# A change to a kernel

A Trainium2 kernel in raw Bass. Each change is traced through the code before it is run; then its result is given, and at the end why.

## The inputs

From the reference program:

~~~python
kernel_name = 'mk_adaln_d2_jaxref_r8_8cc295'
~~~

The reference program's inputs, by name, type and shape:

~~~text
L0_attn_x: float32 [8, 512, 128]
L0_attn_W_qkv_v: float32 [32, 128]
L0_attn_W_qkv_u: float32 [384, 32]
L0_attn_W_o_v: float32 [32, 128]
L0_attn_W_o_u: float32 [128, 32]
L0_ffn_w_gate: float32 [352, 128]
L0_ffn_w_up: float32 [352, 128]
L0_ffn_w_down: float32 [128, 352]
L0_c: float32 [8, 128]
L0_wmod: float32 [128, 768]
L1_attn_Wq: float32 [128, 1024]
L1_attn_Wk: float32 [128, 1024]
L1_attn_Wv: float32 [128, 1024]
L1_attn_Wo: float32 [1024, 128]
L1_attn_Kq: float32 [16, 64, 64]
L1_attn_Kk: float32 [16, 64, 64]
L1_ffn_Wg: float32 [128, 8]
L1_ffn_W11: float32 [8, 128, 256]
L1_ffn_W12: float32 [8, 128, 256]
L1_ffn_W2: float32 [8, 256, 128]
L1_c: float32 [8, 128]
L1_wmod: float32 [128, 768]
~~~

## The kernel

This version passes the check below. Parts that the changes do not touch are left out, as marked.

~~~python
import numpy as np
import concourse.bass as bass
from concourse import mybir
from concourse.alu_op_type import AluOpType as ALU
from contextlib import ExitStack
F32 = mybir.dt.float32
BF16 = mybir.dt.bfloat16
I32 = mybir.dt.int32
U32 = mybir.dt.uint32
ACT = mybir.ActivationFunctionType
AX = mybir.AxisListType
P = 128
B, T, C = 8, 512, 128
NT = T // P
H0, D0, R0 = 16, 8, 32
NG = H0 // 4
UNITS = NG * NT
# ... lines 18 to 20 left out
H1, D1, F1 = 16, 64, 128
VW = D1 + 1
I1, E1 = 256, 8
EPS_LN, EPS_F, EPS_K, EPS_Q = 1e-5, 1e-12, 1e-8, 1e-12
# ... lines 25 to 30 stand in the diff
    g0_ready s1_ps s1_red nm_ready nmT_ps s2_ps exp_done pv_done ot_ready oT_ps y_ready yT_ps yT_ready
    u2_ps u2_ready at_ps
    var_f rstd_f hq_ready hqT_ps hqT_ready gu_ps sg_ready hh_ready hq2_ready hdT_ps hdT_ready dn_ps dn_added
    cols_a var_a rstd_a xn_a hT_ps_a hT_a g1_ready f_ps d_ready e_ready r_ready n_ready feat_ready v_ready
    tq_ps tq_ready tk_ps tk_ready a_ps am_ready o_ps kv_ps yl_ready kvs_ready wt_ps wt_ready wo_ps wo_added
    cols_m var_m rstd_m xn_m hT_ps_m hT_m lg_ps lm_ready le_ready gv_ps sm_ready fu_ready ex_ps ex_read
# ... lines 37 to 88 stand in the diff
        do("out0", l0, l1 is not None)
def ffn_phase(do, m, f, q):
    if m is not None:
        do("norm_m", m)
    if f is not None:
        do("norm_f", f)
    if m is not None:
        do("turn_m", m)
    if f is not None:
        do("quant_x", f)
    if m is not None:
        do("router", m)
# ... lines 101 to 108 left out
        if f is not None and e in (1, 3):
            do("quant_h", f, e // 2)
        if f is not None and e in (2, 4):
# ... lines 112 to 115 left out
        if f is not None and e in (5, 6):
# ... lines 117 to 120 left out
def whole(round_end, do, loop):
# ... lines 122 to 127 left out
        attention_phase(do, b, b + 1)
        ffn_phase(do, b, b + 1, b + 2)
        round_end(b + 3, True)
# ... lines 131 to 141 stand in the diff
        def sb(name, shape, dt=F32):
            return ctx.enter_context(nc.sbuf_tensor(name, shape, dt))
        def dram(name, shape, dt=F32):
            return nc.dram_tensor(name, shape, dt, kind="Internal").ap()
        def sem(name):
            return ctx.enter_context(nc.semaphore(name))
        S = {name: sem(name) for name in WITHIN}
# ... lines 149 to 154 left out
        mod_rows, mod_out, mod_cols, dve_step = sem("mod_rows"), sem("mod_out"), sem("mod_cols"), S["dve_step"]
        bank = [ctx.enter_context(nc.psum_tensor(f"bank{i}", [P, 512], F32)) for i in range(8)]
        ident, identb = sb("ident", [P, P]), sb("identb", [P, P], BF16)
# ... lines 158 to 162 left out
        hTa = sb("hTa", [P, T])
# ... lines 164 to 171 left out
        QS, KS = sb("QS", [P, H0, T], BF16), sb("KS", [P, H0, T], BF16)
        VA = sb("VA", [P, NT, H0, 32])
        NM, NMB, NMT = sb("NM", [P, NT * H0]), sb("NMB", [P, 2 * NT * H0], BF16), sb("NMT", [P, P], BF16)
        OT = sb("OT", [P, T])
        den = sb("den", [P, NT, 4])
        Y = sb("Y", [P, NT, C])
        amax, scale, inv = sb("amax", [P, 44]), sb("scale", [P, 44]), sb("inv", [P, 44])
        wqf, wkf, wv1 = sb("wqf", [P, H1 * D1]), sb("wkf", [P, H1 * D1]), sb("wv1", [P, H1 * D1])
# ... lines 180 to 184 left out
        fsum, frec = sb("fsum", [P, 2, 16]), sb("frec", [P, 2, 16])
        VB = sb("VB", [P, 2, H1, VW])
        KVS = sb("KVS", [P, H1, VW])
        z1 = sb("z1", [P, 4])
# ... lines 189 to 192 left out
        arena = sb("arena", [P, 18432])
        QF = arena[:, 0:4096].rearrange("p (b h f) -> p b h f", b=2, h=H1)
        KF = arena[:, 4096:8192].rearrange("p (b h f) -> p b h f", b=2, h=H1)
# ... lines 196 to 198 left out
        YL = arena[:, 11264:13312].rearrange("p (b h d) -> p b h d", b=2, h=H1)
        YLT = arena[:, 13312:14336].rearrange("p (c t) -> p c t", c=8)
        PT = arena[:, 14336:18432].rearrange("p (b j t) -> p b j t", b=2, j=4)
# ... lines 202 to 256 left out
        turns += [(raw[:, h * D1:(h + 1) * D1], rawT[:, s, h], P, D1)
                  for s, raw in enumerate((raw_q, raw_k)) for h in range(H1)]
        NPLAIN = len(turns)
# ... lines 260 to 267 stand in the diff
                sp.dma_start(dst, src).then_inc(w_in, 16)
            sp.wait_ge(mod_rows, 12)
            sp.dma_start(mod_d, modr[:, :, :]).then_inc(mod_out, 16)
# ... lines 271 to 273 left out
            def mod_row(n, l):
                return mod_d.rearrange("b k c -> b (k c)")[n if isinstance(n, slice) else bass.ds(n, 1),
                                                           6 * C * l:6 * C * (l + 1)].broadcast_to([P, 6 * C])
# ... lines 277 to 281 left out
            def split(n, beside):
# ... lines 283 to 285 left out
                sp.dma_start(QS[MROW:MROW + 2, :, :].rearrange("p h t -> p (h t)"),
                             QS[64:66, :, :].rearrange("p h t -> p (h t)")).then_inc(S["stack_in"], 16)
                wait_run("parts_out", n, 32)
                for s, (stack, copies) in enumerate(((QS, COPIES_Q), (KS, COPIES_K))):
                    for r, part in enumerate(copies):
                        sp.dma_start(stack[D0 * r:D0 * (r + 1), :, :],
                                     parts_d[s, part].rearrange("h d t -> d h t")).then_inc(S["stack_in"], 16)
            def gates0(n):
                sp.wait_ge(rounds_done, n + 1)
                sp.dma_start(rows0[:, :, :].rearrange("p k c -> p (k c)"), mod_row(n, 0)).then_inc(S["rows0_in"], 16)
            def gates1(n):
                sp.wait_ge(rounds_done, n + 2)
                sp.dma_start(rows1[:, :, :].rearrange("p k c -> p (k c)"), mod_row(n, 1)).then_inc(S["rows1_in"], 16)
            def maxima_turn(n):
# ... lines 300 to 302 left out
                for i in range(NT):
                    sp.dma_start(QS[MROW:MROW + 2, :, i * P:(i + 1) * P], nm_d[:, i]).then_inc(S["nm_in"], 16)
# ... lines 305 to 307 left out
            own = dict(load_q=load_q, split=split, gates0=gates0, gates1=gates1, maxima_turn=maxima_turn, finish=finish)
# ... lines 309 to 312 left out
        def _(pool):
            done = [0]
            def step(ins):
                done[0] += 1
                ins.then_inc(pool_step, 1)
                pool.wait_ge(pool_step, done[0])
# ... lines 319 to 323 left out
            step(nc.gpsimd.affine_select(out=ident[:, :], in_=ident[:, :], compare_op=ALU.not_equal, fill=1.0,
# ... lines 325 to 327 left out
            nc.gpsimd.tensor_copy(identb[:, :], ident[:, :]).then_inc(consts, 1)
            pool.wait_ge(consts, 8)
            def wait(name, k):
                pool.wait_ge(S[name], k)
            def wait_run(name, n, k):
                pool.wait_ge(S[name], n * PER[name] + k)
            def power(kind):
                def run(n, *beside):
# ... lines 336 to 351 stand in the diff
            whole(round_end, lambda name, *k: own[name](*k) if name in own else None, pool.Fori(0, B - 1))
        @block.scalar
        def _(act):
            act.wait_ge(w_in, 16 * len(loads))
            nc.scalar.activation(raw_c, raw_c, ACT.Silu).then_inc(silu_c, 1)
            for n, (src, dst, k, m) in enumerate(turns):
                act.wait_ge(set_ps, n + 1)
                nc.scalar.copy(dst, bank[n % 8][0:m, 0:k]).then_inc(set_ev, 1)
            n = len(turns)
            for w in (wqf, wkf):
                for g in range(2):
                    act.wait_ge(set_ps, n + 1)
                    nc.scalar.copy(w[:, g * 512:(g + 1) * 512], bank[n % 8][:, :]).then_inc(set_ev, 1)
                    n += 1
            def wait(name, k):
                act.wait_ge(S[name], k)
            def wait_run(name, n, k):
                act.wait_ge(S[name], n * PER[name] + k)
            def modulated(kind, dst, src, c, s):
                def run(n, *beside):
                    wait(f"cols_{kind}", 1)
                    wait(f"hT_ps_{kind}", 1)
                    nc.scalar.activation(dst, src, ACT.Identity, scale=cols[kind][:, c:c + 1],
                                         bias=cols[kind][:, s:s + 1]).then_inc(S[f"hT_{kind}"], 1)
                return run
            def low_rank(n, beside):
                wait("u_ps", 1)
                nc.scalar.copy(uT, bank[7][0:R0, :]).then_inc(S["u_ready"], 1)
            def qkv(n, beside):
                for s in range(2):
                    wait("qk_ps", s + 1)
                    nc.scalar.copy(parts[:, 3 * s, :], bank[5 + s][:, :]).then_inc(S["hi_ready"], 1)
# ... lines 384 to 399 stand in the diff
                wait("u2_ps", 1)
                nc.scalar.copy(U2, bank[6][0:R0, :]).then_inc(S["u2_ready"], 1)
            def quant_x(n):
                wait("hqT_ps", 1)
                nc.scalar.copy(hqT, bank[7][:, :]).then_inc(S["hqT_ready"], 1)
            def gate_up(n, i):
# ... lines 406 to 409 left out
            def down(n, j, beside):
                wait("hdT_ps", j + 1)
                if j >= 2:
# ... lines 413 to 428 stand in the diff
            def turn_k(n, k):
                wait("tk_ps", k + 1)
                nc.scalar.copy(TK[:, k % 2], bank[1][:, :].rearrange("p (h t) -> p h t", h=4)).then_inc(S["tk_ready"], 1)
            def project(n, i):
                for r in range(2):
                    wait("wt_ps", 2 * i + r + 1)
                    nc.scalar.copy(YLT[:, 4 * r:4 * r + 4, :], bank[1][:, :].rearrange("p (k t) -> p k t", k=4)).then_inc(S["wt_ready"], 1)
            def router(n):
                wait("lm_ready", 1)
                nc.scalar.activation(lg[:, :, :], lg[:, :, :], ACT.Exp).then_inc(S["le_ready"], 1)
            def gate_value(n, u):
                wait("gv_ps", u + 1)
                if u >= 2:
                    wait("fu_ready", u - 1)
                nc.scalar.activation(SGM[:, u % 2, :], bank[2 * (u % 2)][:, :], ACT.Silu).then_inc(S["sm_ready"], 1)
# ... lines 444 to 458 stand in the diff
                return steps[0]
            def step(ins):
                dve.wait_ge(dve_step, mark(ins))
            def wait(name, k):
                dve.wait_ge(S[name], k)
            def wait_run(name, n, k):
                dve.wait_ge(S[name], n * PER[name] + k)
            def quantize(src, dst, n, nb, scratch):
                qv, qc, qt = (t[0:n, 0:nb * BLK].rearrange("p (b k) -> p b k", k=BLK) for t in scratch)
                wide = lambda t: t[0:n, 0:nb].unsqueeze(2).broadcast_to([n, nb, BLK])
# ... lines 469 to 478 left out
            nc.vector.memset(QS[32:64, :, :], 0.0).then_inc(consts, 1)
            nc.vector.memset(QS[64:128, :, :], 0.0).then_inc(consts, 1)
            nc.vector.memset(KS[32:64, :, :], 1.0).then_inc(consts, 1)
            nc.vector.memset(KS[64:128, :, :], 0.0).then_inc(consts, 1)
            nc.vector.memset(VB[:, :, :, :], 1.0).then_inc(consts, 1)
# ... lines 484 to 486 left out
            nc.vector.memset(VA[:, :, :, D0:D0 + 1], 1.0).then_inc(consts, 1)
# ... lines 488 to 494 left out
            for l in range(2):
                dve.wait_ge(set_ps, last + 3 * l + 2)
                for j in range(6):
                    src = bank[2 * l + j // 4][0:B, (j % 4) * C:(j % 4 + 1) * C]
                    dst = modr[:, 6 * l + j, :]
                    if j in (GA, GB):
# ... lines 501 to 504 left out
                        nc.vector.scalar_tensor_tensor(dst, dst, 0.25, sgn, ALU.max, ALU.mult).then_inc(mod_rows, 1)
                        dve.wait_ge(mod_rows, 6 * l + j + 1)
                    else:
                        nc.vector.tensor_scalar(dst, src, 1.0 if j in (CA, CB) else 0.0, None, ALU.add).then_inc(mod_rows, 1)
                dve.wait_ge(set_ps, last + 3 * l + 3)
                pc = bank[4 + l][:, 0:6 * B].rearrange("p (j b) -> p j b", j=6)
                for j in range(6):
                    nc.vector.tensor_scalar(modT[:, 0:B, 6 * l + j], pc[:, j, :], 1.0 if j in (CA, CB) else 0.0, None,
                                            ALU.add).then_inc(mod_cols, 1)
            dve.wait_ge(mod_cols, 12)
            dve.wait_ge(consts, 8)
            def normed(kind, x, dst, n):
                if kind != "f":
                    nc.vector.tensor_copy(cols[kind][:, :], modT[:, bass.ds(n, 1), :].rearrange("p o k -> p (o k)")).then_inc(S[f"cols_{kind}"], 1)
                for i in range(NT):
                    m = mark(nc.vector.bn_stats(stats[kind][:, i, :], x[:, i, :]))
                dve.wait_ge(dve_step, m)
                for i in range(NT):
                    m = mark(nc.vector.bn_aggr(mv[kind][:, i, :], stats[kind][:, i, :]))
                dve.wait_ge(dve_step, m)
                nc.vector.tensor_scalar(var[kind][:, :], mv[kind][:, :, 1], EPS_LN, None, ALU.add).then_inc(S[f"var_{kind}"], 1)
            def scaled(kind, x, dst, n):
                wait(f"rstd_{kind}", 1)
                for i in range(NT):
                    ins = nc.vector.tensor_scalar(dst[:, i, :], x[:, i, :], mv[kind][:, i, 0:1], rstd[kind][:, i:i + 1],
                                                  ALU.subtract, ALU.mult)
                    if kind != "f":
                        ins.then_inc(S[f"xn_{kind}"], 1)
                    else:
                        m = mark(ins)
                if kind == "f":
                    dve.wait_ge(dve_step, m)
            wide = lambda rows, r, n, k: rows[0:n, r, :].unsqueeze(1).broadcast_to([n, k, C])
            def norm_q(n, beside):
                wait_run("x_in", n, 16)
                normed("q", xin, xn[:, 0], n)
            def turn_q0(n, beside):
                scaled("q", xin, xn[:, 0], n)
            def split(n, beside):
# ... lines 544 to 551 left out
                nc.vector.tensor_copy(VA[:, :, :, 0:D0], bank[7][:, :].rearrange("p (i h d) -> p i h d", i=NT, h=H0)).then_inc(S["v0_ready"], 1)
            def gates0(n):
                wait_run("rows0_in", n, 16)
# ... lines 555 to 585 stand in the diff
                wait("at_ps", 1)
                nc.vector.tensor_tensor(xb0[:, :, :], xin[:, :, :], bank[7][:, :].rearrange("p (i c) -> p i c", i=NT),
                                        ALU.add).then_inc(S["x_used"], 1)
            def norm_f(n):
                wait_run("x_used", n, 1)
                normed("f", xb0, xn[:, 1], n)
            def quant_x(n):
                scaled("f", xb0, xn[:, 1], n)
                step(nc.vector.tensor_tensor(h2, xn[:, 1], wide(rows0, CB, P, NT), ALU.mult))
                step(nc.vector.tensor_tensor(h2, h2, wide(rows0, SB_, P, NT), ALU.add))
                quantize(h2.rearrange("p i (b k) -> p (i b) k", k=BLK),
                         hq.rearrange("p i (b k) -> p (i b) k", k=BLK), P, 32, quant_ffn).then_inc(S["hq_ready"], 1)
            def gate_up(n, i):
                wait("sg_ready", i + 1)
                nc.vector.tensor_tensor(hh[:, i % 2, :], sg[:, i % 2, :], bank[6][:, 0:I0], ALU.mult).then_inc(S["hh_ready"], 1)
            def quant_h(n, pair):
# ... lines 602 to 606 left out
            def down(n, j, beside):
                wait("dn_ps", j + 1)
                nc.vector.tensor_tensor(xb0[:, j, :], xb0[:, j, :], bank[7][:, 384:512], ALU.add).then_inc(S["dn_added"], 1)
            def norm_a(n):
                wait("dn_added", NT)
                normed("a", xb0, xn[:, 1], n)
            def turn_a(n):
                scaled("a", xb0, xn[:, 1], n)
# ... lines 615 to 626 stand in the diff
                nc.vector.tensor_tensor(F[:, :, D1:F1], w(fmin), f, ALU.subtract).then_inc(S["d_ready"], 1)
            def f_sum(n, u):
# ... lines 629 to 650 stand in the diff
                                        causal[:, :].unsqueeze(1).broadcast_to([P, 4, P]), ALU.mult).then_inc(S["am_ready"], 1)
            def attend(n, k):
# ... lines 653 to 662 stand in the diff
                if i == 0:
# ... lines 664 to 669 stand in the diff
            def norm_m(n):
                wait("wo_added", NT)
                normed("m", xb1, xn[:, 0], n)
            def turn_m(n):
                scaled("m", xb1, xn[:, 0], n)
            def router(n):
                w8 = lambda t: t.unsqueeze(2).broadcast_to([P, NT, E1])
                wait("lg_ps", 1)
                logits = bank[0][:, 0:NT * E1].rearrange("p (i e) -> p i e", i=NT)
                step(nc.vector.tensor_reduce(lmx[:, :], logits, AX.X, ALU.max))
# ... lines 680 to 686 left out
                dve.wait_ge(dve_step, m)
                for i in range(NT):
                    m = mark(nc.vector.max_index(topi[:, i, :], top[:, i, :], lg[:, i, :]))
                dve.wait_ge(dve_step, m)
# ... lines 691 to 700 left out
            def gate_value(n, u):
# ... lines 702 to 705 left out
                nc.vector.tensor_tensor(FU[:, e % 2, k, :], SGM[:, u % 2, :], bank[2 * (u % 2) + 1][:, :],
                                        ALU.mult).then_inc(S["fu_ready"], 1)
            def expert_out(n, e):
# ... lines 709 to 713 left out
                for i in range(NT):
# ... lines 715 to 717 left out
                    else:
                        ins = nc.vector.scalar_tensor_tensor(acc[:, i, :], o, wgt[:, i, e:e + 1], acc[:, i, :], ALU.mult, ALU.add)
                ins.then_inc(S["ex_read"], 1)
            def finish(n):
                wait("ex_read", E1)
                step(nc.vector.tensor_tensor(acc[:, :, :], acc[:, :, :], wide(rows1, GB, P, NT), ALU.mult))
                nc.vector.tensor_tensor(acc[:, :, :], xb1[:, :, :], acc[:, :, :], ALU.add).then_inc(S["out_ready"], 1)
            def round_end(n, ffn):
                step(nc.vector.memset(lmx[:, :], 0.0))
                dve.wait_ge(S["arrived"], 3)
                dve.sem_clear(cleared)
# ... lines 729 to 738 stand in the diff
        def _(pe):
            def mm(o, l, r, start=True, stop=True):
                return nc.tensor.matmul(o, l, r, start=start, stop=stop)
# ... lines 742 to 744 left out
            for n, (src, dst, k, m) in enumerate(turns):
# ... lines 746 to 749 left out
                nc.tensor.transpose(bank[n % 8][0:m, 0:k], src, ident[0:k, 0:k]).then_inc(set_ps, 1)
# ... lines 751 to 759 left out
            for l in range(2):
                for part, (lo, hi) in enumerate(((0, 512), (512, 768))):
                    mm(bank[2 * l + part][0:B, 0:hi - lo], cT[:, l], raw_mod[:, l, lo:hi]).then_inc(set_ps, 1)
# ... lines 763 to 767 left out
            def wait(name, k):
                pe.wait_ge(S[name], k)
            def wait_run(name, n, k):
                pe.wait_ge(S[name], n * PER[name] + k)
            def turned(kind, n, src, dst):
                for i in range(NT):
                    wait(f"xn_{kind}", i + 1)
                    ins = nc.tensor.transpose(dst[:, i * P:(i + 1) * P], src[:, i, :], ident[:, :])
                ins.then_inc(S[f"hT_ps_{kind}"], 1)
            def turn_q0(n, beside):
# ... lines 778 to 780 left out
            def low_rank(n, beside):
                wait("hT_q", 1)
                mm(bank[7][0:R0, :], wvT[:, :], hTq).then_inc(S["u_ps"], 1)
            def qkv(n, beside):
# ... lines 785 to 788 left out
                for s in range(2):
                    mm(bank[5 + s][:, :], wuT[:, s * C:(s + 1) * C], uT).then_inc(S["qk_ps"], 1)
# ... lines 791 to 804 stand in the diff
            def ring(n, item):
                at = RING.index(item)
                if at >= 2:
# ... lines 808 to 837 stand in the diff
                    ins = nc.tensor.transpose(bank[5][:, i * P:(i + 1) * P], Y[:, i, :], ident[:, :])
                ins.then_inc(S["yT_ps"], 1)
                wait("yT_ready", 1)
                mm(bank[6][0:R0, :], wovT[:, :], YT).then_inc(S["u2_ps"], 1)
                wait("u2_ready", 1)
                wait("g0_ready", 1)
                for i in range(NT):
                    ins = mm(bank[7][:, i * C:(i + 1) * C], U2[:, i * P:(i + 1) * P], wou_g[:, :])
                ins.then_inc(S["at_ps"], 1)
            def quant_x(n):
# ... lines 848 to 851 left out
            def gate_up(n, i):
# ... lines 853 to 857 left out
                mm(bank[6][:, 0:I0], hqT[:, i * P:(i + 1) * P], wupT[:, :]).then_inc(S["gu_ps"], 1)
            def down(n, j, beside):
# ... lines 860 to 864 left out
                for k, (o, w) in enumerate(IC):
                    ins = nc.tensor.transpose(bank[7][0:w, k * P:(k + 1) * P], hq2[:, j % 2, o:o + w], ident[:, :])
                ins.then_inc(S["hdT_ps"], 1)
                wait("hdT_ready", j + 1)
                for k, (o, w) in enumerate(IC):
                    ins = mm(bank[7][:, 384:512], hdT[0:w, j % 2, k, :], wdT_g[0:w, k, :], k == 0, k == 2)
                ins.then_inc(S["dn_ps"], 1)
            def turn_a(n):
# ... lines 873 to 887 stand in the diff
                return ins
            def turn_q(n, k):
                i, g = k // 4, k % 4
                if k >= 1:
# ... lines 892 to 903 stand in the diff
                for j in range(4):
                    ins = mm(bank[2][:, j * P:(j + 1) * P], TK[:, k % 2, j, :], TQ[:, k % 2, j, :])
                ins.then_inc(S["a_ps"], 1)
# ... lines 907 to 913 stand in the diff
                    wait("kvs_ready", k - 3)
                for j in range(4):
                    h = 4 * g + j
                    o = bank[3][:, j * VW:(j + 1) * VW]
                    ins = mm(o, AM[:, k % 2, j, :], VB[:, i % 2, h, :], True, i == 0)
                    if i >= 1:
                        ins = mm(o, TQ[:, k % 2, j, :], KVS[:, h, :], False, True)
# ... lines 921 to 929 left out
            def project(n, i):
                k = 4 * i + 4
                wait("yl_ready", k)
                wait("tk_ready", min(k + 2, STEPS))
# ... lines 934 to 942 left out
                wait("kvs_ready", min(k + 1, STEPS))
# ... lines 944 to 948 left out
            def turn_m(n):
                turned("m", n, xn[:, 0], bank[4])
            def router(n):
# ... lines 952 to 955 left out
            def gate_value(n, u):
# ... lines 957 to 961 left out
                mm(bank[2 * (u % 2)][:, :], w11[:, e, k * P:(k + 1) * P], hTm)
                mm(bank[2 * (u % 2) + 1][:, :], w12[:, e, k * P:(k + 1) * P], hTm).then_inc(S["gv_ps"], 1)
            def expert_out(n, e):
# ... lines 965 to 967 left out
                for i in range(NT):
                    for k in range(2):
# ... lines 970 to 977 stand in the diff
                wait("v0_ready", 1)
                if ffn:
# ... lines 980 to 982 left out
            whole(round_end, lambda name, *k: own[name](*k) if name in own else None, pe.Fori(0, B - 1))
# ... lines 984 to 999 left out
~~~

## The check

Each version is built for the chip and then run in the instruction-level simulator with its race detector on. The run must end, and the outputs must be finite and agree with the reference within bounds. A version can fail by a data race, a semaphore race, a deadlock, NaN or inf, wrong values, a read of memory that it has not written, or a refusal by the build. The simulator fills memory that was never written with NaN and refuses most reads of bytes that still belong to an earlier tile.

## Change 1, to the kernel above

~~~diff
--- before.py
+++ after.py
@@ -25,6 +25,7 @@
 SA, CA, GA, SB_, CB, GB = range(6)
 COPIES_Q, COPIES_K = (0, 0, 1, 1, 0, 2), (0, 1, 0, 1, 2, 0)
 MROW = len(COPIES_Q) * D0
+GAP = 8
 STEPS = NT * 4
 WITHIN = """
     cols_q var_q rstd_q xn_q hT_ps_q hT_q u_ps u_ready qk_ps hi_ready v0_ps v0_ready
@@ -37,52 +38,73 @@
     dve_step arrived""".split()
 PER = dict(x_in=16, split_ready=2, parts_out=32, stack_in=16 * 13, rows0_in=16, rows1_in=16, nmT_ready=1, nm_out=16,
            nm_in=16 * NT, x_used=1, out_ready=1, out_stored=16)
+def layer0_tiles(do, n):
+    for t in range(4 * H0 + 2):
+        if t < 4 * H0:
+            do("s1", n, t)
+        if t >= 2:
+            do("s1_max", n, t - 2)
+        yield
+    do("maxima_turn", n)
+    for _ in range(GAP):
+        yield
+    for k in range(4 * UNITS + 4):
+        m, j = k // 4, k % 4
+        if j == 3 and m % 4 == 0 and m > 0:
+            do("group", n, m // 4 - 1)
+        if m < UNITS:
+            do("s2", n, k)
+        if j == 1 and m > 0:
+            do("pv", n, m - 1)
+        yield
 def attention_phase(do, l1, l0):
     if l0 is not None:
         do("gates0", l0)
+    tiles = layer0_tiles(do, l0) if l0 is not None else iter(())
     if l1 is not None:
         do("gates1", l1)
-    for U in range(6):
-        if l1 is not None:
-            do("features", l1, U)
-        if l0 is not None and U < 4:
-            do("maxima", l0, U)
-    if l1 is not None:
-        do("features_end", l1, 0)
+        do("features", l1, 0)
+        for U in range(5):
+            do("shift", l1, U)
+            next(tiles, None)
+            do("features", l1, U + 1)
+            next(tiles, None)
         do("turn_q", l1, 0)
         do("turn_k", l1, 0)
         do("scores", l1, 0)
-    for n in range(STEPS):
-        i, g = n // 4, n % 4
-        more = l1 is not None and n + 1 < STEPS
-        if l1 is not None and g == 3 and i + 1 < NT:
-            do("features_end", l1, i + 1)
-        if more:
-            do("turn_q", l1, n + 1)
-        if l0 is not None and n < 6:
-            do("maxima", l0, 4 + 2 * n)
-        if l0 is not None and 7 <= n < 15:
-            do("probabilities", l0, 2 * (n - 7))
-        if more:
-            do("turn_k", l1, n + 1)
-        if l1 is not None and g < 3 and i + 1 < NT:
-            do("features", l1, 6 * (i + 1) + 2 * g)
-            do("features", l1, 6 * (i + 1) + 2 * g + 1)
-        if l1 is not None:
+        for n in range(STEPS):
+            more = n + 1 < STEPS
+            U = 3 * ((n + 1) // 2) + 3 if n % 2 else 3 * (n // 2) + 5
+            if more:
+                do("turn_q", l1, n + 1)
+            next(tiles, None)
+            if U < 6 * NT:
+                do("shift", l1, U)
+            elif n % 2:
+                do("shift_end", l1)
+            next(tiles, None)
+            if more:
+                do("turn_k", l1, n + 1)
+            if U + 1 < 6 * NT:
+                do("features", l1, U + 1)
+            next(tiles, None)
             do("attend", l1, n)
-        if l0 is not None and n < 6:
-            do("maxima", l0, 5 + 2 * n)
-        if l0 is not None and n == 6:
-            do("maxima_turn", l0)
-        if l0 is not None and 7 <= n < 15:
-            do("probabilities", l0, 2 * (n - 7) + 1)
-        if l1 is not None and g == 0 and i > 0:
-            do("project", l1, i - 1)
-        if more:
-            do("scores", l1, n + 1)
-    if l0 is not None:
-        do("probabilities", l0, UNITS)
-        do("probabilities", l0, UNITS + 1)
+            next(tiles, None)
+            do("divide", l1, n)
+            next(tiles, None)
+            do("divided", l1, n)
+            if n % 2 and U + 1 < 6 * NT:
+                do("shift", l1, U + 1)
+                do("features", l1, U + 2)
+            next(tiles, None)
+            if n % 4 == 0 and n > 0:
+                do("project", l1, n // 4 - 1)
+            next(tiles, None)
+            if more:
+                do("scores", l1, n + 1)
+            next(tiles, None)
+    for _ in tiles:
+        pass
     if l1 is not None:
         do("project", l1, NT - 1)
     if l0 is not None:
@@ -131,11 +153,11 @@
     attention_phase(do, B - 1, None)
     ffn_phase(do, B - 1, None, None)
 RING = []
-for _m in range(UNITS + 2):
-    if _m < UNITS:
-        RING += [("s", 4 * _m + j) for j in range(4)]
-    if _m % 4 == 1 and _m > 1:
-        RING.append(("t", (_m - 5) // 4))
+for _k in range(4 * UNITS + 4):
+    if _k % 16 == 3 and _k > 3:
+        RING.append(("t", _k // 16 - 1))
+    if _k < 4 * UNITS:
+        RING.append(("s", _k))
 def build(nc, a, out):
     ctx = ExitStack()
     with ctx:
@@ -260,8 +282,9 @@
         turns += [(g[:, q * C:(q + 1) * C], w[:, q * WR:(q + 1) * WR], WR, P)
                   for g, w in ((gq, wgT), (uq, wupT)) for q in range(4)]
         turns += [(dq[:, o:o + n], wdT[0:n, k, :], P, n) for k, (o, n) in enumerate(IC)]
-        def feature_rows(i, part):
-            return (QF, KF)[part // 2][:, i % 2, 8 * (part % 2):8 * (part % 2) + 8, :]
+        def feature_rows(u):
+            h = u // 2
+            return (QF, KF)[u % 2][:, (h // 2) % 2, 8 * (h % 2):8 * (h % 2) + 8, :]
         @block.sync
         def _(sp):
             for dst, src in loads:
@@ -336,16 +359,16 @@
                     wait(f"var_{kind}", 1)
                     nc.gpsimd.tensor_tensor(rstd[kind][:, :], var[kind][:, :], expo[:, :], ALU.pow).then_inc(S[f"rstd_{kind}"], 1)
                 return run
-            def features(n, U):
-                i, part = U // 6, U % 6
-                if not 1 <= part <= 4:
+            def shift(n, U):
+                h, kind = U // 3, U % 3
+                if kind == 0:
                     return
-                u = 4 * i + part - 1
+                u = 2 * h + kind - 1
                 wait("r_ready", u + 1)
-                v = feature_rows(i, part - 1).rearrange("p h (s f) -> p (h s) f", s=2)
+                v = feature_rows(u).rearrange("p h (s f) -> p (h s) f", s=2)
                 nc.gpsimd.tensor_tensor(v, v, frec[:, u % 2, :].unsqueeze(2).broadcast_to([P, 16, D1]),
                                         ALU.mult).then_inc(S["n_ready"], 1)
-            own = dict(features=features, norm_q=power("q"), norm_f=power("f"), norm_a=power("a"), norm_m=power("m"))
+            own = dict(shift=shift, norm_q=power("q"), norm_f=power("f"), norm_a=power("a"), norm_m=power("m"))
             def round_end(n, ffn):
                 pool.drain().then_inc(S["arrived"], 1)
                 pool.wait_ge(rounds_done, n)
@@ -384,16 +407,13 @@
             def maxima_turn(n):
                 wait("nmT_ps", 1)
                 nc.scalar.copy(NMT[:, :], bank[5][:, 0:64].bitcast(BF16)).then_inc(S["nmT_ready"], 1)
-            def probabilities(n, m):
-                if m >= UNITS:
-                    return
-                if m >= 2:
+            def s2(n, k):
+                m, j = k // 4, k % 4
+                if m >= 2 and j == 0:
                     wait("pv_done", m - 1)
-                for j in range(4):
-                    k = 4 * m + j
-                    wait("s2_ps", k + 1)
-                    nc.scalar.activation(PT[:, m % 2, j, :], bank[5 + RING.index(("s", k)) % 2][:, :],
-                                         ACT.Exp, scale=float(D0) ** -0.5).then_inc(S["exp_done"], 1)
+                wait("s2_ps", k + 1)
+                nc.scalar.activation(PT[:, m % 2, j, :], bank[5 + RING.index(("s", k)) % 2][:, :],
+                                     ACT.Exp, scale=float(D0) ** -0.5).then_inc(S["exp_done"], 1)
             def out0(n, beside):
                 wait("yT_ps", 1)
                 nc.scalar.copy(YT, bank[5][:, :]).then_inc(S["yT_ready"], 1)
@@ -413,16 +433,16 @@
                     wait("dn_ps", j - 1)
                 nc.scalar.copy(hdT[:, j % 2, 0:2, :], bank[7][:, 0:256].rearrange("p (k t) -> p k t", k=2))
                 nc.scalar.copy(hdT[0:96, j % 2, 2, :], bank[7][0:96, 256:384]).then_inc(S["hdT_ready"], 1)
-            def features(n, U):
-                i, part = U // 6, U % 6
-                if part < 4:
-                    F = feature_rows(i, part)
-                    wait("d_ready", 4 * i + part + 1)
+            def shift(n, U):
+                h, kind = U // 3, U % 3
+                if kind < 2:
+                    F = feature_rows(2 * h + kind)
+                    wait("d_ready", 2 * h + kind + 1)
                     nc.scalar.activation(F, F, ACT.Exp).then_inc(S["e_ready"], 1)
                 else:
-                    h = 8 * (part - 4)
                     wait("f_ps", U + 1)
-                    nc.scalar.copy(VB[:, i % 2, h:h + 8, 0:D1], bank[0][:, :].rearrange("p (h d) -> p h d", h=8)).then_inc(S["v_ready"], 1)
+                    nc.scalar.copy(VB[:, (h // 2) % 2, 8 * (h % 2):8 * (h % 2) + 8, 0:D1],
+                                   bank[0][:, :].rearrange("p (h d) -> p h d", h=8)).then_inc(S["v_ready"], 1)
             def turn_q(n, k):
                 wait("tq_ps", k + 1)
                 nc.scalar.copy(TQ[:, k % 2], bank[1][:, :].rearrange("p (h t) -> p h t", h=4)).then_inc(S["tq_ready"], 1)
@@ -444,15 +464,15 @@
             own = dict(
                 turn_q0=modulated("q", hTq, bank[7][:, :], CA, SA), turn_a=modulated("a", hTa[:, :], bank[7][:, :], 6 + CA, 6 + SA),
                 turn_m=modulated("m", hTm, bank[4][:, :], 6 + CB, 6 + SB_), low_rank=low_rank, qkv=qkv,
-                maxima_turn=maxima_turn, probabilities=probabilities, out0=out0, quant_x=quant_x, gate_up=gate_up, down=down,
-                features=features, turn_q=turn_q, turn_k=turn_k, project=project, router=router, gate_value=gate_value)
+                maxima_turn=maxima_turn, s2=s2, out0=out0, quant_x=quant_x, gate_up=gate_up, down=down,
+                shift=shift, turn_q=turn_q, turn_k=turn_k, project=project, router=router, gate_value=gate_value)
             def round_end(n, ffn):
                 act.drain().then_inc(S["arrived"], 1)
                 act.wait_ge(rounds_done, n)
             whole(round_end, lambda name, *k: own[name](*k) if name in own else None, act.Fori(0, B - 1))
         @block.vector
         def _(dve):
-            steps = [0]
+            steps, z_done = [0], [0]
             def mark(ins):
                 steps[0] += 1
                 ins.then_inc(dve_step, 1)
@@ -555,31 +575,28 @@
                 nc.vector.tensor_tensor(wou_g[:, :], wouT[:, :], rows0[0:R0, GA, :], ALU.mult)
                 nc.vector.tensor_tensor(wdT_g[:, 0:2, :], wdT[:, 0:2, :], wide(rows0, GB, P, 2), ALU.mult)
                 nc.vector.tensor_tensor(wdT_g[0:96, 2, :], wdT[0:96, 2, :], rows0[0:96, GB, :], ALU.mult).then_inc(S["g0_ready"], 1)
-            def maxima(n, h):
+            def s1_max(n, u):
+                h, i = u // 4, u % 4
                 nm = NM[:, :].rearrange("p (i h) -> p i h", i=NT)
-                for i in range(NT):
-                    u = 4 * h + i
-                    wait("s1_ps", u + 1)
-                    nc.vector.tensor_reduce(nm[:, i, h:h + 1], bank[5 + u % 3][:, :], AX.X, ALU.max,
-                                            negate=True).then_inc(S["s1_red"], 1)
+                wait("s1_ps", u + 1)
+                nc.vector.tensor_reduce(nm[:, i, h:h + 1], bank[5 + u % 3][:, :], AX.X, ALU.max,
+                                        negate=True).then_inc(S["s1_red"], 1)
             def maxima_turn(n):
                 wait("s1_red", 4 * H0)
                 step(nc.vector.tensor_copy(NMB[:, 0:64], NM[:, :]))
                 nc.vector.tensor_tensor(NMB[:, 64:128], NM[:, :], NMB[:, 0:64], ALU.subtract).then_inc(S["nm_ready"], 1)
-            def probabilities(n, m):
-                if m % 4 == 0 and m > 0:
-                    g = m // 4 - 1
-                    wait("pv_done", m)
+            def pv(n, m):
+                if m % 4 == 3:
+                    wait("pv_done", m + 1)
                     nc.vector.tensor_copy(OT[:, :], bank[7][:, :]).then_inc(S["ot_ready"], 1)
-                if m % 4 == 1 and m > 1:
-                    g = (m - 5) // 4
-                    wait("oT_ps", g + 1)
-                    o = bank[5 + RING.index(("t", g)) % 2][:, :].rearrange("p (i j d) -> p i j d", i=NT, j=4)
-                    step(nc.vector.reciprocal(den[:, :, :], o[:, :, :, D0]))
-                    for i in range(NT):
-                        y = Y[:, i, 32 * g:32 * g + 32].rearrange("p (j d) -> p j d", j=4)
-                        ins = nc.vector.tensor_tensor(y, o[:, i, :, 0:D0], den[:, i, :].unsqueeze(2).broadcast_to([P, 4, D0]), ALU.mult)
-                    ins.then_inc(S["y_ready"], 1)
+            def group(n, g):
+                wait("oT_ps", g + 1)
+                o = bank[5 + RING.index(("t", g)) % 2][:, :].rearrange("p (i j d) -> p i j d", i=NT, j=4)
+                step(nc.vector.reciprocal(den[:, :, :], o[:, :, :, D0]))
+                for i in range(NT):
+                    y = Y[:, i, 32 * g:32 * g + 32].rearrange("p (j d) -> p j d", j=4)
+                    ins = nc.vector.tensor_tensor(y, o[:, i, :, 0:D0], den[:, i, :].unsqueeze(2).broadcast_to([P, 4, D0]), ALU.mult)
+                ins.then_inc(S["y_ready"], 1)
             def out0(n, beside):
                 if beside:
                     wait("wo_added", NT)
@@ -615,12 +632,12 @@
             def gates1(n):
                 wait_run("rows1_in", n, 16)
                 nc.vector.tensor_tensor(wo1_g[:, :, :], wo1[:, :, :], wide(rows1, GA, P, 8), ALU.mult).then_inc(S["g1_ready"], 1)
-            def f_shift(n, i, part):
-                u = 4 * i + part
+            def f_shift(n, U):
+                u = 2 * (U // 3) + U % 3
                 f = bank[0][:, :].rearrange("p (h d) -> p h d", h=8)
-                F = feature_rows(i, part)
+                F = feature_rows(u)
                 w = lambda t: t[:, u % 2, :].unsqueeze(2).broadcast_to([P, 8, D1])
-                wait("f_ps", 6 * i + part + 1)
+                wait("f_ps", U + 1)
                 nc.vector.tensor_reduce(fmax[:, u % 2, :], f, AX.X, ALU.max)
                 step(nc.vector.tensor_reduce(fmin[:, u % 2, :], f, AX.X, ALU.min))
                 nc.vector.tensor_tensor(F[:, :, 0:D1], f, w(fmax), ALU.subtract)
@@ -629,22 +646,22 @@
                 wait("e_ready", u + 1)
                 if u >= 2:
                     wait("n_ready", u - 1)
-                step(nc.vector.tensor_reduce(fsum[:, u % 2, :], feature_rows(u // 4, u % 4).rearrange("p h (s f) -> p (h s) f", s=2), AX.X, ALU.add))
+                step(nc.vector.tensor_reduce(fsum[:, u % 2, :], feature_rows(u).rearrange("p h (s f) -> p (h s) f", s=2), AX.X, ALU.add))
                 nc.vector.reciprocal(frec[:, u % 2, :], fsum[:, u % 2, :]).then_inc(S["r_ready"], 1)
             def f_floor(n, u):
-                F = feature_rows(u // 4, u % 4)
+                F = feature_rows(u)
                 wait("n_ready", u + 1)
                 nc.vector.tensor_scalar(F, F, EPS_F, None, ALU.max).then_inc(S["feat_ready"], 1)
-            def features(n, U):
-                i, part = U // 6, U % 6
-                if part < 4:
-                    f_shift(n, i, part)
-                if 1 <= part <= 4:
-                    f_sum(n, 4 * i + part - 1)
-                if 2 <= part <= 4:
-                    f_floor(n, 4 * i + part - 2)
-            def features_end(n, i):
-                f_floor(n, 4 * i + 3)
+            def shift(n, U):
+                h, kind = U // 3, U % 3
+                if kind < 2:
+                    f_shift(n, U)
+                if kind > 0:
+                    f_sum(n, 2 * h + kind - 1)
+                if kind != 1 and U > 0:
+                    f_floor(n, 2 * h - 1 + kind // 2)
+            def shift_end(n):
+                f_floor(n, 4 * NT - 1)
             def scores(n, k):
                 wait("a_ps", k + 1)
                 nc.vector.tensor_tensor(AM[:, k % 2], bank[2][:, :].rearrange("p (h t) -> p h t", h=4),
@@ -653,10 +670,7 @@
                 i, g = k // 4, k % 4
                 wait("o_ps", k + 1)
                 o = bank[3][:, 0:4 * VW].rearrange("p (h d) -> p h d", h=4)
-                step(nc.vector.tensor_scalar(z1[:, :], o[:, :, D1], EPS_F, None, ALU.add))
-                step(nc.vector.reciprocal(z1[:, :], z1[:, :]))
-                nc.vector.tensor_tensor(YL[:, i % 2, 4 * g:4 * g + 4, :], o[:, :, 0:D1],
-                                        z1[:, :].unsqueeze(2).broadcast_to([P, 4, D1]), ALU.mult).then_inc(S["yl_ready"], 1)
+                z_done[0] = mark(nc.vector.tensor_scalar(z1[:, :], o[:, :, D1], EPS_F, None, ALU.add))
                 wait("kv_ps", k + 1)
                 kv = bank[4][:, 0:4 * VW].rearrange("p (h d) -> p h d", h=4)
                 s = KVS[:, 4 * g:4 * g + 4, :]
@@ -664,6 +678,15 @@
                     nc.vector.tensor_copy(s, kv).then_inc(S["kvs_ready"], 1)
                 else:
                     nc.vector.tensor_tensor(s, kv, s, ALU.add).then_inc(S["kvs_ready"], 1)
+            def divide(n, k):
+                dve.wait_ge(dve_step, z_done[0])
+                z_done[0] = mark(nc.vector.reciprocal(z1[:, :], z1[:, :]))
+            def divided(n, k):
+                i, g = k // 4, k % 4
+                o = bank[3][:, 0:4 * VW].rearrange("p (h d) -> p h d", h=4)
+                dve.wait_ge(dve_step, z_done[0])
+                nc.vector.tensor_tensor(YL[:, i % 2, 4 * g:4 * g + 4, :], o[:, :, 0:D1],
+                                        z1[:, :].unsqueeze(2).broadcast_to([P, 4, D1]), ALU.mult).then_inc(S["yl_ready"], 1)
             def project(n, i):
                 wait("wo_ps", i + 1)
                 nc.vector.tensor_tensor(xb1[:, i, :], xb0[:, i, :], bank[4][:, 0:C], ALU.add).then_inc(S["wo_added"], 1)
@@ -729,10 +752,10 @@
                 steps[0] = 0
                 nc.vector.memset(lmx[:, :], 0.0).then_inc(rounds_done, 1)
             own = dict(
-                norm_q=norm_q, turn_q0=turn_q0, split=split, gates0=gates0, maxima=maxima, maxima_turn=maxima_turn,
-                probabilities=probabilities, out0=out0, norm_f=norm_f, quant_x=quant_x, gate_up=gate_up, quant_h=quant_h,
-                down=down, norm_a=norm_a, turn_a=turn_a, gates1=gates1, features=features, features_end=features_end,
-                scores=scores, attend=attend, project=project, norm_m=norm_m, turn_m=turn_m, router=router,
+                norm_q=norm_q, turn_q0=turn_q0, split=split, gates0=gates0, s1_max=s1_max, maxima_turn=maxima_turn,
+                pv=pv, group=group, out0=out0, norm_f=norm_f, quant_x=quant_x, gate_up=gate_up, quant_h=quant_h,
+                down=down, norm_a=norm_a, turn_a=turn_a, gates1=gates1, shift=shift, shift_end=shift_end,
+                scores=scores, attend=attend, divide=divide, divided=divided, project=project, norm_m=norm_m, turn_m=turn_m, router=router,
                 gate_value=gate_value, expert_out=expert_out, finish=finish)
             whole(round_end, lambda name, *k: own[name](*k) if name in own else None, dve.Fori(0, B - 1))
         @block.tensor
@@ -791,14 +814,13 @@
                 for i in range(NT):
                     ins = mm(bank[7][:, i * C:(i + 1) * C], uT[:, i * P:(i + 1) * P], wuT[:, 2 * C:3 * C])
                 ins.then_inc(S["v0_ps"], 1)
-            def maxima(n, h):
-                if h == 0:
+            def s1(n, u):
+                if u == 0:
                     wait_run("stack_in", n, PER["stack_in"])
-                for i in range(NT):
-                    u = 4 * h + i
-                    if u >= 3:
-                        wait("s1_red", u - 2)
-                    mm(bank[5 + u % 3][:, :], QS[:, h, i * P:(i + 1) * P], KS[:, h, :]).then_inc(S["s1_ps"], 1)
+                if u >= 3:
+                    wait("s1_red", u - 2)
+                h, i = u // 4, u % 4
+                mm(bank[5 + u % 3][:, :], QS[:, h, i * P:(i + 1) * P], KS[:, h, :]).then_inc(S["s1_ps"], 1)
             def maxima_turn(n):
                 wait("nm_ready", 1)
                 nc.tensor.transpose(bank[5][:, 0:64].bitcast(BF16), NMB[:, :], identb[:, :]).then_inc(S["nmT_ps"], 1)
@@ -808,30 +830,27 @@
                     kind, k = RING[at - 2]
                     wait("exp_done" if kind == "s" else "y_ready", k + 1)
                 return bank[5 + at % 2]
-            def probabilities(n, m):
-                if m == 0:
+            def s2(n, k):
+                if k == 0:
                     wait_run("nm_in", n, PER["nm_in"])
-                if m < UNITS:
-                    g, c = m // 4, m % 4
-                    for j in range(4):
-                        dst = ring(n, ("s", 4 * m + j))
-                        mm(dst[:, :], KS[:, 4 * g + j, c * P:(c + 1) * P], QS[:, 4 * g + j, :]).then_inc(S["s2_ps"], 1)
-                if 1 <= m <= UNITS:
-                    g, c = (m - 1) // 4, (m - 1) % 4
-                    if c == 0 and g >= 1:
-                        wait("ot_ready", g)
-                    wait("exp_done", 4 * m)
-                    for j in range(4):
-                        ins = mm(bank[7][32 * j:32 * j + 32, :], VA[:, c, 4 * g + j, :], PT[:, (m - 1) % 2, j, :],
-                                 start=c == 0, stop=c == NT - 1)
-                    ins.then_inc(S["pv_done"], 1)
-                if m % 4 == 1 and m > 1:
-                    g = (m - 5) // 4
-                    wait("ot_ready", g + 1)
-                    dst = ring(n, ("t", g))
-                    for i in range(NT):
-                        ins = nc.tensor.transpose(dst[:, i * P:(i + 1) * P], OT[:, i * P:(i + 1) * P], ident[:, :])
-                    ins.then_inc(S["oT_ps"], 1)
+                g, c, j = k // 16, k // 4 % 4, k % 4
+                dst = ring(n, ("s", k))
+                mm(dst[:, :], KS[:, 4 * g + j, c * P:(c + 1) * P], QS[:, 4 * g + j, :]).then_inc(S["s2_ps"], 1)
+            def pv(n, m):
+                g, c = m // 4, m % 4
+                if c == 0 and g >= 1:
+                    wait("ot_ready", g)
+                wait("exp_done", 4 * m + 4)
+                for j in range(4):
+                    ins = mm(bank[7][32 * j:32 * j + 32, :], VA[:, c, 4 * g + j, :], PT[:, m % 2, j, :],
+                             start=c == 0, stop=c == NT - 1)
+                ins.then_inc(S["pv_done"], 1)
+            def group(n, g):
+                wait("ot_ready", g + 1)
+                dst = ring(n, ("t", g))
+                for i in range(NT):
+                    ins = nc.tensor.transpose(dst[:, i * P:(i + 1) * P], OT[:, i * P:(i + 1) * P], ident[:, :])
+                ins.then_inc(S["oT_ps"], 1)
             def out0(n, beside):
                 wait("y_ready", NG)
                 for i in range(NT):
@@ -873,15 +892,15 @@
                 wait("v0_ready", 1)
                 turned("a", n, xn[:, 1], bank[7])
             def features(n, U):
-                i, part = U // 6, U % 6
-                w = (wqf, wkf, wv1)[part // 2]
+                h, kind = U // 3, U % 3
+                w = (wqf, wkf, wv1)[kind]
                 if U >= 1:
-                    i_, part_ = (U - 1) // 6, (U - 1) % 6
-                    if part_ < 4:
-                        wait("d_ready", 4 * i_ + part_ + 1)
+                    if kind == 0:
+                        wait("v_ready", h)
                     else:
-                        wait("v_ready", 2 * i_ + part_ - 3)
-                mm(bank[0][:, :], hTa[:, i * P:(i + 1) * P], w[:, 512 * (part % 2):512 * (part % 2 + 1)]).then_inc(S["f_ps"], 1)
+                        wait("d_ready", 2 * h + kind)
+                mm(bank[0][:, :], hTa[:, (h // 2) * P:(h // 2 + 1) * P],
+                   w[:, 512 * (h % 2):512 * (h % 2 + 1)]).then_inc(S["f_ps"], 1)
             def four_turned(F, i, g):
                 for j in range(4):
                     ins = nc.tensor.transpose(bank[1][:, j * P:(j + 1) * P], F[:, i % 2, 4 * g + j, :], ident[:, :])
@@ -892,12 +911,12 @@
                     wait("tk_ready", k)
                 if k >= 6 and g == 2:
                     wait("wt_ready", 2 * ((k - 6) // 4 + 1))
-                wait("feat_ready", 4 * i + 1 + g // 2)
+                wait("feat_ready", 2 * (k // 2) + 1)
                 four_turned(QF, i, g).then_inc(S["tq_ps"], 1)
             def turn_k(n, k):
                 i, g = k // 4, k % 4
                 wait("tq_ready", k + 1)
-                wait("feat_ready", 4 * i + 3 + g // 2)
+                wait("feat_ready", 2 * (k // 2) + 2)
                 four_turned(KF, i, g).then_inc(S["tk_ps"], 1)
             def scores(n, k):
                 wait("tk_ready", k + 1)
@@ -907,7 +926,7 @@
             def attend(n, k):
                 i, g = k // 4, k % 4
                 wait("am_ready", k + 1)
-                wait("v_ready", 2 * i + 1 + g // 2)
+                wait("v_ready", k // 2 + 1)
                 if k >= 1:
                     wait("yl_ready", k)
                 if i >= 1:
@@ -970,8 +989,8 @@
                         ins = mm(bank[4][:, i * C:(i + 1) * C], FU[:, e % 2, k, i * P:(i + 1) * P], w2[:, e, k, :], k == 0, k == 1)
                 ins.then_inc(S["ex_ps"], 1)
             own = dict(
-                turn_q0=turn_q0, low_rank=low_rank, qkv=qkv, maxima=maxima, maxima_turn=maxima_turn,
-                probabilities=probabilities, out0=out0, quant_x=quant_x, gate_up=gate_up, down=down, turn_a=turn_a,
+                turn_q0=turn_q0, low_rank=low_rank, qkv=qkv, s1=s1, maxima_turn=maxima_turn,
+                s2=s2, pv=pv, group=group, out0=out0, quant_x=quant_x, gate_up=gate_up, down=down, turn_a=turn_a,
                 features=features, turn_q=turn_q, turn_k=turn_k, scores=scores, attend=attend,
                 project=project, turn_m=turn_m, router=router, gate_value=gate_value, expert_out=expert_out)
             def round_end(n, ffn):
~~~

### Trace

1. Hunks in order.
- `GAP = 8`: constant for idle yields.
- `layer0_tiles`, `attention_phase`: layer-0 work becomes a generator of single tiles, and layer-1 features are reordered as (Q, K, V) per half of eight heads. `divide`, `divided` and `shift_end` are new names.
- `RING`: order over banks 5 and 6 rebuilt per `_k`.
- `feature_rows(u)`: one index u = 2h or 2h+1 into QF/KF.
- Pool `shift`: frec multiply, `r_ready` to `n_ready`.
- ACT `s2`, `shift`: PT, VB, `exp_done`, `e_ready`, `v_ready`.
- DVE `s1_max`, `pv`, `group`, `f_shift`, `f_sum`, `f_floor`, `shift`, `shift_end`: NM, OT, den, Y, F, `feat_ready`.
- DVE `attend` is split into `attend`, `divide`, `divided`: z1, bank 3, YL, bank 4, KVS.
- PE `s1`, `s2`, `pv`, `group`, `features` and the `feat_ready`/`v_ready` thresholds. The `own` tables are renamed.

2. Layer-0 maxima. PE `s1(u)` writes bank 5+u%3 after `wait("s1_red", u - 2)`. For u=3 that is s1_red 1, from `s1_max(0)` in tile 2. For u=63 it is 61, from `s1_max(60)` in tile 62. `s1_max(63)` runs in tile 65, and `maxima_turn` then waits for 64. Each wait names an event placed earlier in the common order, so no cycle forms here.

3. Does the ring order match emission? RING puts ("t",0) before ("s",19), and the generator emits `group(0)` at k=19 (m=4, j=3) before `s2(19)`. The others fall at 35, 51 and 67, and the loop runs to k=67. The index of t0 is 19, so its ring wait is exp_done 18. s20 has index 21 and waits for y_ready 1, which `group(0)` gives. The banks alternate correctly.

4. PT and bank 7. ACT at m=2, j=0 waits for pv_done 1, which PE `pv(0)` gives at k=5. PE `pv(m)` waits for `exp_done` 4m+4 and is emitted after s2(4m+5). `pv(4)` has c=0 and waits for ot_ready 1, given by DVE `pv(3)`, emitted at k=17, while PE `pv(4)` comes at k=21. DVE rewrites OT in `pv(7)` (k=33), after `group(0)` waited for `oT_ps` 1. Closed by that wait.

5. Feature prologue. Features 0 to 5 are emitted, with shifts 0 to 4.
- shift 0: f_shift u0.
- shift 1: f_shift u1, f_sum u0.
- shift 2: V, f_sum u1, floor 2·0-1+1 = 0.
- shift 3: f_shift u2, floor 1.
- shift 4: f_shift u3, f_sum u2.
`turn_q(0)` needs feat_ready 1 and `turn_k(0)` needs 2, both reached. PE `features(3)` waits for v_ready 1, `features(4)` for d_ready 3 and `features(5)` for d_ready 4. Each covers the last reader of bank 0.

6. Main loop indices.
- n=0: U=5, shift 5, features 6.
- n=1: U=6, shift 6, features 7, shift 7, features 8. `turn_q(2)` needs feat_ready 3, from shift 5; `turn_k(2)` needs 4, from shift 6, which precedes it.
- n=2: U=8, shift 8, features 9.
- n=5: U=12, u=8, slot 0 half 0. Its old readers are steps 0 and 1, and `wait("f_ps", 13)` follows them on PE, whose matmuls complete in program order.
- n=11: U=21, shifts 21 and 22, features 22 and 23.
- n=12: U=23, shift 23.
The schedule reaches every U once.

7. The end of the loop. The branch is `if U < 6 * NT: ... elif n % 2: do("shift_end", l1)`. For n=13, U = 3·7+3 = 24, so `shift_end` runs, floors u=15 and brings feat_ready to 16, which `turn_k(14)` needs. For n=14, U = 26 and n is even, so nothing runs. For n=15, U = 3·8+3 = 27, which is not below 24, and n is odd: `shift_end` runs a second time.

8. What does the second one touch? `f_floor(n, 15)` waits for n_ready 16, already met, and executes `nc.vector.tensor_scalar(F, F, EPS_F, None, ALU.max)` in place. u=15 gives h=7, KF, slot 1, heads 8 to 15. The maximum is idempotent, so values stay, and feat_ready goes to 17 while no wait asks for more than 16. The memory write itself remains.

9. Which reads of those bytes can be in flight?
- `turn_k(15)` was issued at n=14. `scores(15)` on DVE waits for a_ps 16, whose matmuls come after that transpose. Ordered.
- `attend(14)` reads heads 8 to 11 for its key-value product. DVE waited for kv_ps 15. Ordered.
- `attend(15)`: DVE still waits for kv_ps 16 unconditionally, so PE forms the product for heads 12 to 15 in that step. Its matmul lines are left out. However, KVS must be features by value columns summed over tokens. The token-partitioned stationary operand for that is KF[:, 1, 12:16], against VB; TK, from transposing it, has features on partitions.

10. Is the write ordered with that read? DVE order is scores(15), tile, second shift_end, tile, tile, attend(15). PE order is scores(15), tile, tile, tile, attend(15). PE's printed waits there are am_ready 16, v_ready 8, yl_ready 15 and `wait("kvs_ready", k - 3)` = 12, all produced on DVE or ACT before the second shift_end. On the other side, DVE waits for o_ps and kv_ps 16 only after its write. Could a layer-0 tile order them? Ten prologue yields and 15·8 more put these tiles at s2 k = 56 to 58. DVE does work only in pv with m%4==3 or in group, and k=57 issues pv(13), so nothing there. In the last phase, with l0 None, no tiles exist at all. The Trainium skill's architecture page states that engines run in parallel and only semaphores order them. A DVE write and a PE read of KF heads 12 to 15 are unordered.

11. The split attend. `divide` waits for z_done's dve_step value before the reciprocal reads z1, and `divided` waits for the reciprocal's. Later marks have larger values, so the lower threshold stays sound. Bank 3 is rewritten only after PE `wait("yl_ready", k)`. PE `project(0)` at n=4 needs yl_ready 4, tk_ready 6 and kvs_ready 5, all emitted earlier. Clean.

12. Weighing. No deadlock or stale index was found, and values should agree. The surplus `shift_end` at n=15 is present on every schedule with a layer-1 batch, and its in-place KF write has no ordering with the PE product of step 15. The operand line is unseen, but the algebra leaves little alternative. The forecast is a data race on KF.

Verdict before the run: it fails with a data race (chance of passing: 8 in 100).

### Result

The version failed with a data race.

~~~text
RaceCondition: Single-core race (core 0)
READ(arena) without proper synchronization with prior op WRITE(arena) which is DVE instruction #560, but this READ is only synchronized with DVE instructions through #559.
Prior Instruction I-2252 : DVE TensorScalarPtr wait:S[n_ready]>=16 out=[dt.float32@arena_set+7168:[[18432, 128], [1, 1024]]] in=[dt.float32@arena_set+7168:[[18432, 128], [1, 1024]], 0.000000000001] op0=AluOpType.max reverse0=False op1=AluOpType.bypass reverse1=False apply_transpose=False is_tensor_scalar_addr=False is_scalar_tensor_tensor=False is_tensor_tensor_scan=False negate_second_output=False  update:S[feat_ready]++1
Current Instruction I-4770 :  PE Matmult wait:S[kvs_ready]>=15 out=[dt.float32@bank4_set:[[512, 128], [1, 65]]] in=[dt.float32@VB_set+1820:[[2080, 128], [1, 65]], dt.float32@arena_set+7680:[[18432, 128], [1, 128]]] start_tensor_calc=True stop_tensor_calc=True tile_size=(128, 128) tile_position=(0, 0) 
~~~

## Trying a fix

Steps 7 to 10 found this fault. DVE #560 is `shift_end` at n=15: arena+7168 is KF slot 1, head 8. PE I-4770 reads arena+7680, head 12, confirming the unseen operand. Its kvs_ready 15 precedes #560. The repair must floor u=15 only at n=13.

~~~diff
--- before.py
+++ after.py
@@ -81,5 +81,5 @@
             if U < 6 * NT:
                 do("shift", l1, U)
-            elif n % 2:
+            elif U == 6 * NT:
                 do("shift_end", l1)
             next(tiles, None)
~~~

U equals 24 only at n=13; n=14 gives 26 and n=15 gives 27, so the floor of u=15 runs once. It brings feat_ready to 16, and `turn_k(14)` waits for 16, which orders every later PE read of KF after it. No count above 16 is waited for. The remaining risk is a second fault in a later phase, which the stopped run did not reach; the printed bank, PT and z1 waits look sound. Chance of passing: 89 in 100.

The patched version passed the check.

The run confirms that one floor of u=15 suffices; the patched version was not run on a chip. This cures the fault: the surplus write is gone, no wait is added and nothing of the change is given up. "must floor u=15 only at n=13" is too strong: after `shift` 23 at n=12, whose `f_sum` leads to n_ready 16, the call would also come before `turn_k(14)`.

## Why change 1 failed

The deciding rule is the message's own: a read must be synchronized with the prior write, whatever value that write stores. The architecture page agrees that engines order through semaphores alone. Before the change, `features_end` ran once per token tile, and the `feat_ready` wait of a later `turn_k` put the floor ahead of the key-value products that read its bytes.

On a chip the second max would store the bits already there, so by the code only the checker objects; not run.

The trace in hindsight. The forecast was right. Steps 7 to 10 decided it. One detail of step 10 is false: its DVE and PE orders leave out a tile. The `next(tiles, None)` after `scores(15)` at the end of n=14 runs k=55, so two tiles (k=55 and 56) stand before the second `shift_end`, and four before `attend(15)` on PE. k=55 has j=3 and m=13, so it issues neither `group` nor `pv`, and the conclusion stands.

Step 9 inferred the KF operand from algebra because the matmul lines were left out, and the message bore it out. Step 10 could list only the printed waits; the message adds a later `kvs_ready` count, which also comes before the second floor. The recount of the tiles holds: 10 + 120 calls come before n=15, and after `shift_end` tiles k=57 and k=58 run, with no DVE work in `pv(13)`. The patched version's pass shows that no second fault was hidden behind this one in the check.

To carry over. When a reordered schedule puts a tail call behind a test of the loop index, evaluate the condition on every remaining trip and count the calls. To the race detector a surplus in-place operation is still a write: it must be ordered, before or after, with every read of the same bytes on another engine, even if it changes no value.
